# A change to a kernel

A Trainium2 kernel in raw Bass. Each change is traced through the code before it is run; then its result is given, and at the end why.

## The inputs

From the reference program:

~~~python
kernel_name = 'mk_perceiver_d1_seqx_r8_58e566'
~~~

The reference program's inputs, by name, type and shape:

~~~text
x: float32 [32, 64, 256]
ctx_2048: float32 [32, 1601, 256]
L0_xattn_wq: float32 [256, 256]
L0_xattn_bq: float32 [256]
L0_xattn_wkv: float32 [512, 256]
L0_xattn_bkv: float32 [512]
L0_xattn_wp: float32 [256, 256]
L0_xattn_bp: float32 [256]
L0_attn_x_proj_w: float32 [160, 256]
L0_attn_dt_proj_w: float32 [256, 128]
L0_attn_dt_proj_b: float32 [256]
L0_attn_A_log: float32 [256, 16]
L0_attn_D_param: float32 [256]
L0_ffn_gate_w: float32 [64, 256]
L0_ffn_w_gate: float32 [64, 96, 256]
L0_ffn_w_up: float32 [64, 96, 256]
L0_ffn_w_down: float32 [64, 256, 96]
~~~

## The kernel

This version passes the check below. Parts that the changes do not touch are left out, as marked.

~~~python
from contextlib import ExitStack
import numpy as np
import concourse.bass as bass
from concourse import mybir
F32 = mybir.dt.float32
F32R = mybir.dt.float32r
BF16 = mybir.dt.bfloat16
U32 = mybir.dt.uint32
ALU = mybir.AluOpType
ACT = mybir.ActivationFunctionType
AX = mybir.AxisListType
P = 128
B, N, D = 32, 64, 256
# ... lines 14 to 16 left out
TOK = B * N
PAIRS = TOK // P
HG = 8
STRIPS = 4
KT = (M + P - 1) // P
NS, R = 16, 128
E, TOPK, FF = 64, 8, 96
CAP = 2 * TOK * TOPK // E
CT = CAP // P
MAGIC = 12582912.0
EPS = 1e-5
STEPS = 4
SLOTS = STEPS * STRIPS
# ... lines 30 to 33 left out
ALL_STRIPS = PAIRS * SLOTS
CLEARS = 2 * SLOTS
Y_CLEARS = 16
XW = D + 2 * TOPK
# ... lines 38 to 43 left out
LAG = 4
LEAD = 6
OF = 4
# ... lines 47 to 66 stand in the diff
def in_flight(G):
    return [(G - 1 - k, k) for k in range(STRIPS) if 0 <= G - 1 - k < ALL_STRIPS]
def values_at(G):
    i, slot = divmod(G, SLOTS)
    if 2 <= slot <= 8 and i < PAIRS:
        return i, 1, slot - 2
    if slot >= 10 and i + 1 < PAIRS:
        return i + 1, 0, slot - 10
    if slot == 0 and 0 < i < PAIRS:
        return i, 0, len(V_UNITS) - 1
    return None
def small_at(G, place):
    i, slot = divmod(G, SLOTS)
    p = mixer_at(G)[0]
# ... lines 81 to 87 stand in the diff
            if 0 <= n < PAIRS * STEPS:
                jobs.append(("O", n))
# ... lines 90 to 95 stand in the diff
def jobs_at(G):
    turns = [("T", G, k) for k in range(STRIPS)] if 0 < G <= ALL_STRIPS else []
    v = [("V",) + values_at(G)] if values_at(G) else []
    keys = [("K", G + LEAD)] if G + LEAD < ALL_STRIPS else []
    if G % SLOTS in NO_VALUES:
# ... lines 101 to 104 left out
START = [("K", 0), ("K", 1), ("XQ", 0), ("K", 2), ("Q", 0), ("K", 3), ("K", 4), ("K", 5)]
JOBS = (START + [("V", 0, 0, unit) for unit in range(len(V_UNITS))]
        + [job for G in range(END) for job in jobs_at(G)])
# ... lines 108 to 119 left out
def part_at(G, at):
    i, slot = divmod(G, SLOTS)
    if slot not in at:
        return None
    ahead, c = at[slot]
    return (2 * i + ahead, c) if 2 * i + ahead < BATCHES else None
# ... lines 126 to 141 stand in the diff
    if isinstance(value, int) and value <= 0:
        return
    eng.wait_ge(sem, value)
class Chain:
    def __init__(self, eng, sem, turn, per, pause=None):
        self.eng, self.sem, self.base, self.per, self.n, self.pause = eng, sem, turn * per, per, 0, pause
    def __call__(self, ins):
        self.n += 1
        ins.then_inc(self.sem, 1)
        self.eng.wait_ge(self.sem, self.base + self.n)
    def carried(self, ins=None):
        if ins is not None:
            self(ins)
        self.n += 1
        self.eng.memset(self.pause, 0.0).then_inc(self.sem, 1)
    def end(self):
        assert self.n == self.per, self.n
def mixer_phase(nc, io, dram):
    with ExitStack() as ctx:
        def sb(name, shape, dt=F32):
            return ctx.enter_context(nc.sbuf_tensor("sb_" + name, shape, dt))
        def sem(name):
            return ctx.enter_context(nc.semaphore(name))
# ... lines 165 to 173 left out
        cols = sb("cols", [P, 2, DT])
# ... lines 175 to 181 left out
        before = sb("before", [P, P], BF16)
        ones = sb("ones", [P, P], BF16)
        iota_e = sb("iota_e", [P, E])
        pause, pause_q, pause_p = (sb(n, [P, 1]) for n in ("pause", "pause_q", "pause_p"))
        neg_half = sb("neg_half", [P, 1])
# ... lines 187 to 191 left out
        Q = [sb(f"Q{n}", [P, STRIPS, 2, 2, N]) for n in range(2)]
# ... lines 193 to 201 left out
        st = sb("st", [P, 64])
# ... lines 203 to 207 left out
        ln2T = sb("ln2T", [P, DT, P])
# ... lines 209 to 220 left out
        bx = sb("bx", [P, NS, P])
        wq_rows, wp_rows = (bx[:, n:n + 4, :].rearrange("p (k a) b -> p k (a b)", k=DT) for n in (4, 8))
        y = z
        x3 = x2
        row3 = sb("row3", [P, XW])
        ln3 = row3[:, 0:D]
        tokid = sb("tokid", [P, TOPK])
        none = sb("none", [P, 4 * XW])
        ln3T = oqT
        pr = sb("pr", [P, E])
        pr2 = sb("pr2", [P, E])
        sel = sb("sel", [P, E], BF16)
# ... lines 233 to 240 left out
        S = ctx.enter_context(nc.psum_tensor("S", [P, 2048], F32))
# ... lines 242 to 259 left out
        ring_full = sem("ring_full")
# ... lines 261 to 267 left out
        s_done = sem("s_done")
        max_done = sem("max_done")
        exp_done = sem("exp_done")
# ... lines 271 to 276 stand in the diff
        bc_out = sem("bc_out")
        b_in = sem("b_in")
        c_in = sem("c_in")
        x3_out = sem("x3_out")
        scattered = sem("scattered")
        idx_seen = sem("idx_seen")
        xe_clear = sem("xe_clear")
        none_up = sem("none_up")
# ... lines 285 to 291 stand in the diff
            (wkv_in[:], io["wkvT"].rearrange("(k p) o -> p k o", p=P)),
            (q_cols[:], io["bq"]), (k_cols[:], io["bk"]),
        )
        loads = (
# ... lines 296 to 299 left out
            (cols[:, 0, :], io["dtb"]), (cols[:, 1, :], io["Dp"]),
# ... lines 301 to 304 left out
        DTB, DP = range(2)
        scores_of = S[:].rearrange("p (c k) -> p c k", c=QUADS)[:, :, 0:CK]
        def step_of(n):
            j, s = divmod(n % SLOTS, STRIPS)
            return divmod(j, DT) + (s,)
        @block.sync
        def _(sp):
# ... lines 312 to 351 left out
            for G in range(END):
                i, slot = divmod(G, SLOTS)
# ... lines 354 to 357 left out
                if slot == 0 and cur:
                    deal_queries(i, 1)
                if slot == 12 and nxt:
# ... lines 361 to 363 left out
                elif G < CLEARS + Y_CLEARS:
                    clear_y(G - CLEARS)
                if slot == 0 and nxt:
                    sp.wait_ge(ring_full, full_at("XQ", i))
                    sp.dma_start(x_q[:], x_rows(i + 1)).then_inc(x_in, 16)
                if slot == 3 and 1 <= i <= PAIRS:
                    after(sp, dve_up, dve_at(i - 2, "X2"))
# ... lines 371 to 373 left out
                if m == 2 and p is not None:
                    sp.wait_ge(ring_free["dve"], free_at("xp", p))
                    sp.dma_start(dram["bc"], BCT[:]).then_inc(bc_out, 16)
                    sp.wait_ge(bc_out, 16 * (p + 1))
                    for part, landed in enumerate((b_in, c_in)):
# ... lines 379 to 386 stand in the diff
        @block.gpsimd
        def _(pool):
            pool.memset(ident[:], 0.0).then_inc(consts, 1)
# ... lines 390 to 392 left out
            pool.memset(neg_half[:], -0.5).then_inc(consts, 1)
            pool.iota(iota_e[:], [[1, E]], base=0, channel_multiplier=0,
                      allow_small_or_imprecise_dtypes=True).then_inc(consts, 1)
            pool.iota(base_e[:], [[CAP, E]], base=0, channel_multiplier=0,
# ... lines 397 to 410 left out
            def rstd_q(i):
                pool.wait_ge(var_up, i + 1)
                pool.tensor_tensor(st[:, 1:2], st[:, 0:1], neg_half[:], ALU.pow).then_inc(rstd_up, 1)
            def part_q(i):
# ... lines 415 to 419 left out
                pool.tensor_tensor(q_own[:], *of_heads, ALU.mult).then_inc(q_up, 1)
            def scan_input(p, unit):
                h, q = divmod(unit, NS // QS)
                if unit == 0:
                    pool.wait_ge(dve_up, dve_at(p, "U"))
                    pool.wait_ge(b_in, (p + 1) * 16)
                if h == 1:
                    pool.wait_ge(dve_y, p * UNITS + q + 1)
                mine = slice(q * QS, (q + 1) * QS)
                pool.tensor_tensor(bx[:, mine, :], u[:, h, :].unsqueeze(1).to_broadcast([P, QS, P]), BC[:, mine, :],
                                   ALU.mult).then_inc(pool_up, 1)
            def scatter(p, part):
                if p == 0 and part == 0:
                    pool.wait_ge(xe_clear, 16 * CLEARS)
                if part == 0:
                    pool.wait_ge(routed, p + 1)
                    pool.tensor_tensor(pause_p[:], neg_half[:], neg_half[:], ALU.add).then_inc(idx_seen, 1)
                    pool.wait_ge(idx_seen, p + 1)
                for t in range(part * TOPK // 4, (part + 1) * TOPK // 4):
                    pool.indirect_dma_start(
                        dram["xe"], bass.IndirectOffsetOnAxis(ap=sc_idx[:, t:t + 1], axis=0),
                        row3[:], None, bounds_check=E * CAP - 1, oob_is_err=False).then_inc(scattered, 16)
            rstd_q(0)
# ... lines 443 to 453 stand in the diff
                if prev and i < PAIRS:
                    for unit in range(UNITS // 2):
# ... lines 456 to 458 left out
                for part in range(4):
                    if ended and i != PAIRS:
                        scatter(i - 2, part)
                    if prev and i < PAIRS:
                        scan_input(i - 1, UNITS // 2 + part)
                if i == PAIRS:
                    for part in range(4):
                        scatter(i - 2, part)
            pool.wait_ge(scattered, 16 * TOPK * PAIRS)
        @block.tensor
        def _(pe):
            def take(*job):
                had = held_by(*job)
                if had is not None:
# ... lines 473 to 488 left out
            def q_mm(pair):
                W = take("Q", pair)
                pe.wait_ge(ring_free["dve"], free_at("XQ", pair))
# ... lines 492 to 517 left out
            def scores(n):
                half, g, s = step_of(n)
                if s == 0 and g == 0:
                    pe.wait_ge(q_in[half], 16 * QUADS * (n // SLOTS + 1))
# ... lines 522 to 538 left out
            def times_v(G):
                strips = in_flight(G)
                if G <= ALL_STRIPS:
                    pe.wait_ge(ring_free["act"], free_at("T", G, 0))
                    if (G - 1) % (2 * STRIPS) == 0:
                        pe.wait_ge(ring_free["dve"], free_at("V", (G - 1) // SLOTS, step_of(G - 1)[0], len(V_UNITS) - 1))
# ... lines 545 to 560 left out
            def turn_two(p, name, src, ready, value):
                W = take(name, p)
                pe.wait_ge(ready, value)
                for k in range(DT):
                    ins = pe.transpose(W[:, k * P:(k + 1) * P], src(k), ident[:])
                ins.then_inc(ring_full, 1)
            def rest(name, p):
# ... lines 568 to 575 left out
                if name == "ln2T":
                    turn_two(p, "ln2T", lambda k: ln2[:, k * P:(k + 1) * P], dve_up, dve_at(p, "LN2"))
                if name == "xp":
                    W = take("xp", p)
                    pe.wait_ge(ring_free["dve"], free_at("ln2T", p))
                    for k in range(DT):
                        pe.matmul(W[:, 0:P], xpT[:, k, 0:R], ln2T[:, k, :], start=(k == 0), stop=(k == DT - 1))
                    for k in range(DT):
                        ins = pe.matmul(W[0:2 * NS, P:2 * P], xpT[:, k, R:R + 2 * NS], ln2T[:, k, :],
# ... lines 585 to 589 left out
                    for h in range(DT):
                        ins = pe.matmul(W[:, h * P:(h + 1) * P], dpT[:, h * P:(h + 1) * P], dlT[:], start=True, stop=True)
                    ins.then_inc(ring_full, 1)
# ... lines 593 to 599 stand in the diff
                    for k in range(DT):
                        ins = pe.matmul(W[:, 0:E], ln3T[:, k, :], gateT[:, k, :], start=(k == 0), stop=(k == DT - 1))
# ... lines 602 to 608 stand in the diff
                h, q = divmod(unit, NS // QS)
                if unit == 0:
                    take("yT", LAST)
                W = ring[bank_of("yT", LAST)]
                pe.wait_ge(dve_y, LAST * UNITS + unit + 1)
                if q == 0:
                    pe.matmul(W[:, h * P:(h + 1) * P], y[:, h, :], ident[:], start=True, stop=False)
                for n in range(q * QS, (q + 1) * QS):
                    ins = pe.matmul(W[:, h * P:(h + 1) * P], bx[:, n, :], ident[:], start=False, stop=(n == NS - 1))
                if unit == UNITS - 1:
                    ins.then_inc(ring_full, 1)
                else:
                    ins.then_inc(y_mm, 1)
            turn_w(wq_rows, S, 1)
            pe.wait_ge(kv_in, 16 * len(kv_loads))
            for name, n in START:
                if name == "K":
                    k_mm(n)
                elif name == "XQ":
# ... lines 628 to 646 left out
            for G in range(END):
# ... lines 648 to 652 left out
                if G % SLOTS in NO_VALUES:
# ... lines 654 to 669 left out
                    small(G, 1)
                    if in_flight(G) and G <= ALL_STRIPS:
                        times_v(G)
# ... lines 673 to 681 stand in the diff
            def part_ctx(batch, c):
                act.wait_ge(ctx_in[c], 16 * (batch + 1))
                if batch > 0:
# ... lines 685 to 703 left out
            def soft(n):
# ... lines 705 to 707 left out
                slot = n % SLOTS
                act.activation(probs[n % 2][:].rearrange("p (c k) -> p c k", c=QUADS), scores_of, ACT.Exp, bias=negmax[:, slot:slot + 1],
                               accum_out=den[:, slot:slot + 1]).then_inc(exp_done, 1)
# ... lines 711 to 713 left out
                if s == 0 and n >= 2 * STRIPS:
                    act.wait_ge(ring_full, full_at("O", n // STRIPS - 2))
                act.activation(OT[n // STRIPS % 2][32 * s:32 * s + 32, :], O[32 * s:32 * s + 32, 0:P], ACT.Copy).then_inc(ot_up, 1)
# ... lines 717 to 723 stand in the diff
                    ins.then_inc(act_up, 1)
            act.wait_ge(kv_in, 16 * len(kv_loads))
            act.activation(wkv_hi[:], wkv_in[:], ACT.Copy).then_inc(wkv_hi_up, 1)
# ... lines 727 to 735 left out
            for G in range(END):
                p, m = mixer_at(G)
# ... lines 738 to 744 left out
                    turned(G, 0)
                    turned(G, 1)
                if part_at(G, PART_AT):
# ... lines 748 to 756 stand in the diff
                    act.wait_ge(dve_up, dve_at(p, "Z"))
                    act.activation(ez, negz, ACT.Exp).then_inc(act_up, 1)
                if strip and G % SLOTS not in NO_VALUES:
                    turned(G, 2)
                if m == 3 and p is not None:
                    act.wait_ge(dve_up, dve_at(p, "EZ"))
                    act.activation(lz, ez1, ACT.Ln).then_inc(act_up, 1)
                if strip:
# ... lines 765 to 774 stand in the diff
        @block.vector
        def _(dve):
            def scale_of(link, rows, s0):
                link(dve.tensor_reduce(st[:, s0:s0 + 1], rows, AX.X, ALU.max, apply_absolute_value=True))
                link(dve.tensor_scalar(st[:, s0:s0 + 1], st[:, s0:s0 + 1], 1.0 / 127.0, 1e-8, ALU.mult, ALU.max))
                link(dve.reciprocal(st[:, s0 + 1:s0 + 2], st[:, s0:s0 + 1]))
# ... lines 781 to 783 left out
            def rounded(link, out, rows, s0):
                link(dve.tensor_scalar(out, rows, st[:, s0 + 1:s0 + 2], MAGIC, ALU.mult, ALU.add))
                link(dve.tensor_scalar(out, out, MAGIC, 127.0, ALU.subtract, ALU.min))
                return dve.tensor_scalar(out, out, -127.0, st[:, s0:s0 + 1], ALU.max, ALU.mult)
            def moments(link, x, s0, bn0):
                link.carried(dve.bn_stats(st[:, bn0:bn0 + 6], x))
                link(dve.bn_aggr(st[:, bn0 + 6:bn0 + 8], st[:, bn0:bn0 + 6]))
                return dve.tensor_scalar(st[:, s0:s0 + 1], st[:, bn0 + 7:bn0 + 8], EPS, None, ALU.add)
            def bank(*job):
                return ring[bank_of(*job)]
            dve.memset(S[:, 512 * (QUADS - 1) + CK_LAST:512 * (QUADS - 1) + CK], LOWEST).then_inc(lowest, 1)
# ... lines 795 to 813 left out
            def moments_q(pair):
                link = Chain(dve, dve_q, pair, Q_LINKS, pause_q[:])
                dve.wait_ge(x_in, 16 * (pair + 1))
                moments(link, x_q[:], 0, 32).then_inc(var_up, 1)
# ... lines 818 to 824 left out
            def x_up(pair):
                dve.wait_ge(ring_full, full_at("XQ", pair))
                dve.tensor_copy(xqT[:].rearrange("p k t -> p (k t)"), bank("XQ", pair)[:, 0:D]).then_inc(ring_free["dve"], 1)
            def q_out(pair):
                dve.wait_ge(ring_full, full_at("Q", pair))
                after(dve, q_up, pair)
                for g in range(DT):
                    ins = dve.tensor_scalar(q_f[:, :, g, :], bank("Q", pair)[:, g * P:(g + 1) * P].rearrange("p (b n) -> p b n", b=2),
                                            q_cols[:, g:g + 1], DH ** -0.5, ALU.add, ALU.mult)
                ins.then_inc(ring_free["dve"], 1)
                dve.wait_ge(ring_free["dve"], free_at("Q", pair))
                dve.memset(pause_q[:], 0.0).then_inc(q_f_up, 1)
            def part_low(batch, c):
                dve.wait_ge(ctx_hi_up, batch * QUADS + c + 1)
                own = slice(c * CK, (c + 1) * CK)
                dve.tensor_tensor(ctx_lo[:, :, own], ctx_t[:, :, own], ctx_hi[:, :, own].bitcast(F32), ALU.subtract).then_inc(ctx_lo_up, 1)
            def v_up(pair, b, unit):
# ... lines 842 to 846 left out
                dve.tensor_copy(V[b][0:keys_in(tiles[-1]), tiles[0]:tiles[-1] + 1, :].rearrange("p t d -> p (t d)"),
                                bank("V", pair, b, unit)[0:keys_in(tiles[-1]), 0:len(tiles) * D]).then_inc(ring_free["dve"], 1)
            def strip_max(n):
                slot = n % SLOTS
                dve.wait_ge(s_done, n + 1)
                dve.tensor_reduce(negmax[:, slot:slot + 1], scores_of, AX.XY, ALU.max, negate=True).then_inc(max_done, 1)
            def norm_o(step):
# ... lines 854 to 858 left out
                dve.reciprocal(rd, den[:, STRIPS * j:STRIPS * (j + 1)]).then_inc(dve_o, 1)
                dve.wait_ge(dve_o, step + 1)
                dve.wait_ge(ring_full, full_at("O", step))
                for h in range(2):
                    rows = slice(h * N, (h + 1) * N)
                    ins = dve.tensor_tensor(
                        o_tok[b * N:(b + 1) * N, g * P:(g + 1) * P].rearrange("n (s h d) -> n s h d", h=2, d=DH)[:, :, h, :],
                        W[rows, 0:P].rearrange("n (s h d) -> n s h d", h=2, d=DH)[:, :, h, :],
                        rd[rows, :].unsqueeze(2).to_broadcast([N, STRIPS, DH]), ALU.mult)
                ins.then_inc(ring_free["dve"], 1)
            def copy_out(name, p, dst):
                dve.wait_ge(ring_full, full_at(name, p))
                dve.tensor_copy(dst, bank(name, p)[:, 0:D]).then_inc(ring_free["dve"], 1)
            def scan_unit(p, unit, link):
                h, q = divmod(unit, NS // QS)
                mine = bx[:, q * QS:(q + 1) * QS, :]
                dve.wait_ge(act_up, act_at(p, "AB" + UNIT_NAMES[unit]))
                link(dve.memset(abar[q].rearrange("p n (b t) -> p n b t", b=2)[:, :, :, 0:1], 0.0))
# ... lines 877 to 886 stand in the diff
                own = slice(q * QS, (q + 1) * QS)
                mine = bx[:, own, :]
                flat = mine.rearrange("p n t -> p (n t)")
                if unit == 0:
                    dve.wait_ge(dve_up, dve_at(LAST, "U"))
                    for k in range(DT):
                        dve.tensor_scalar(y[:, k, :], ln2T[:, k, :], cols[:, DP, k:k + 1], None, ALU.mult)
                    dve.wait_ge(b_in, (LAST + 1) * 16)
                if h == 1:
                    dve.wait_ge(y_mm, q + 1)
                dve.tensor_tensor(mine, u[:, h, :].unsqueeze(1).to_broadcast([P, QS, P]), BC[:, own, :], ALU.mult).then_inc(last_in, 1)
                dve.wait_ge(act_up, act_at(LAST, "AB" + UNIT_NAMES[unit]))
# ... lines 899 to 922 stand in the diff
                if m == 3:
                    W = bank("dt", p)
                    dve.wait_ge(ring_full, full_at("dt", p))
                    link(dve.tensor_scalar(z[:, 0, :], W[:, 0:P], cols[:, DTB, 0:1], None, ALU.add))
                    dve.tensor_scalar(z[:, 1, :], W[:, P:2 * P], cols[:, DTB, 1:2], None, ALU.add).then_inc(ring_free["dve"], 1)
                    dve.wait_ge(ring_free["dve"], free_at("dt", p))
                    up(dve.scalar_tensor_tensor(negz, z[:], -1.0, z[:], ALU.mult, ALU.min))
                if m == 13:
                    after(dve, x3_out, 16 * p)
# ... lines 932 to 938 stand in the diff
                    dve.wait_ge(act_up, act_at(p, "PROBS"))
                    link(dve.reciprocal(st[:, 26:27], st[:, 25:26]))
                    link.carried(dve.tensor_scalar(pr[:], pr[:], st[:, 26:27], None, ALU.mult))
# ... lines 942 to 948 stand in the diff
                    link(dve.tensor_tensor(oq[:], o_tok[:], bv_row[:], ALU.add))
                    up(quantise(link, oq[:], oq[:], 4))
                if m == 1:
                    dve.wait_ge(xr_in, 16 * (p + 1))
                    link(dve.tensor_tensor(x_res[:], x_res[:], bp_row[:], ALU.add))
                    if p == LAST:
                        early_route.append(route_begin(LAST - 1))
                    after(dve, x3_out, 16 * p)
                    dve.wait_ge(ring_full, full_at("proj", p))
                    dve.tensor_tensor(x2[:], bank("proj", p)[:, 0:D], x_res[:], ALU.add).then_inc(ring_free["dve"], 1)
                    dve.wait_ge(ring_free["dve"], free_at("proj", p))
                    up(dve.bn_stats(st[:, 40:46], x2[:]))
                    dve.wait_ge(dve_up, dve_at(p, "X2"))
                    link.carried()
                    link(dve.bn_aggr(st[:, 46:48], st[:, 40:46]))
                    up(dve.tensor_scalar(st[:, 8:9], st[:, 47:48], EPS, None, ALU.add))
                    dve.wait_ge(pool_up, pool_at(p, "R2"))
                    up(dve.tensor_scalar(ln2[:], x2[:], st[:, 46:47], st[:, 9:10], ALU.subtract, ALU.mult))
                if m == 2:
                    after(dve, bc_out, 16 * p)
                    if p == LAST:
                        route_end(LAST - 1, early_route[0])
                    W = bank("xp", p)
                    dve.wait_ge(ring_full, full_at("xp", p))
                    link(dve.tensor_copy(dlT[:], W[:, 0:P]))
                    dve.tensor_copy(BCT[:], W[0:2 * NS, P:2 * P]).then_inc(ring_free["dve"], 1)
                if m == 3:
                    dve.wait_ge(act_up, act_at(p, "EXPZ"))
                    up(dve.tensor_scalar(ez1, ez, 1.0, None, ALU.add))
                    dve.wait_ge(dve_up, dve_at(p, "EZ"))
                    link(dve.scalar_tensor_tensor(negz, ez1, 1.0, ez, ALU.subtract, ALU.subtract))
                    dve.wait_ge(act_up, act_at(p, "LNZ"))
                    link(dve.tensor_tensor(negz, lz, negz, ALU.subtract))
                    link(dve.scalar_tensor_tensor(dt_[:], z[:], 0.0, negz, ALU.max, ALU.add))
                    up(dve.tensor_tensor(u[:], dt_[:], ln2T[:], ALU.mult))
# ... lines 984 to 993 stand in the diff
                    W = bank("pos", p)
                    dve.wait_ge(ring_full, full_at("pos", p))
# ... lines 996 to 1001 stand in the diff
                                                ALU.mult, accum_out=slot_[:, t:t + 1])
            def route_begin(p):
                link = Chain(dve, dve_r, p, ROUTE_LINKS)
# ... lines 1005 to 1009 left out
            def route_end(p, link):
                link(dve.scalar_tensor_tensor(pos, idx, -float(CAP), slot_, ALU.mult, ALU.add))
                link(dve.tensor_scalar(ok, pos, float(CAP), None, ALU.is_lt))
                link(dve.tensor_tensor(scores_all[:, bass.ds(p * TOPK, TOPK)], top[:], ok, ALU.mult))
                link(dve.tensor_scalar(row3[:, D:D + TOPK], idx, 1.0, None, ALU.add))
                link(dve.tensor_scalar(row3[:, D + TOPK:XW], tokid[:], float(p * P * TOPK), None, ALU.add))
                link(dve.tensor_scalar(out_, ok, -float(2 * E * CAP), float(2 * E * CAP), ALU.mult, ALU.add))
                dve.tensor_tensor(out_, out_, slot_, ALU.add).then_inc(dve_r, 1)
                dve.wait_ge(dve_r, p * ROUTE_LINKS + ROUTE_LINKS)
# ... lines 1019 to 1025 left out
            dve.tensor_tensor(wkv_lo[:], wkv_in[:], wkv_hi[:].bitcast(F32), ALU.subtract).then_inc(wkv_lo_up, 1)
# ... lines 1027 to 1034 left out
            for name, n in START:
                if name == "XQ":
                    x_up(0)
                if name == "Q":
# ... lines 1039 to 1047 left out
            for G in range(END):
                i, slot = divmod(G, SLOTS)
                p, m = mixer_at(G)
                mix, nxt = p is not None, i + 1 < PAIRS
                v = values_at(G)
                for job in small_at(G, 0) if slot in FREED_FIRST else []:
                    if job[0] == "O":
                        norm_o(job[1])
                    if job[0] == "oqT":
# ... lines 1057 to 1103 stand in the diff
        def sb(name, shape, dt=F32):
            return ctx.enter_context(nc.sbuf_tensor("sb_" + name, shape, dt))
        def sem(name):
            return ctx.enter_context(nc.semaphore(name))
        X3_AT = E // 2
# ... lines 1109 to 1114 left out
        place = sb("place", [P, CT])
# ... lines 1116 to 1126 left out
        G = ctx.enter_context(nc.psum_tensor("G", [P, CAP], F32))
        U = ctx.enter_context(nc.psum_tensor("U", [P, CAP], F32))
# ... lines 1129 to 1157 left out
        def _(sp):
# ... lines 1159 to 1171 left out
            for e in range(E):
# ... lines 1173 to 1175 left out
                if e == X3_AT:
                    sp.dma_start(dram["x3_sb"][:], dram["x3"].rearrange("(i p) d -> p i d", p=P)).then_inc(dram["x3_in"], 16)
                load_d(e)
        @block.gpsimd
        def _(pool):
# ... lines 1181 to 1192 left out
            for n in range(DEEP):
                pool.wait_ge(y_out[n], rows_out(E))
# ... lines 1195 to 1264 left out
        def _(dve):
            def split(e):
                dve.wait_ge(w_hi_up, e + 1)
                dve.tensor_tensor(w_lo[e % 2][:], wgu[e % 2][:], w_hi[e % 2][:].bitcast(F32), ALU.subtract).then_inc(w_lo_up, 1)
# ... lines 1269 to 1272 left out
            def split_down(e):
# ... lines 1274 to 1276 left out
                dve.tensor_tensor(hid_lo[e % 2][:], hid[:], hid_hi[e % 2][:].bitcast(F32), ALU.subtract).then_inc(down_lo_up, 1)
            def find_places(e):
                dve.wait_ge(x_in[e % 2], in_count(e))
                dve.scalar_tensor_tensor(match[:], xg[e % 2][:, :, D:D + TOPK], float(e + 1), xg[e % 2][:, :, D + TOPK:XW],
                                         ALU.is_equal, ALU.mult).then_inc(match_up, 1)
                dve.wait_ge(match_up, e + 1)
                dve.tensor_reduce(place[:], match[:], AX.X, ALU.add).then_inc(place_sum, 1)
# ... lines 1284 to 1286 left out
                dve.tensor_scalar(places[e % PLACES][:], place[:], float(NO_PLACE), None, ALU.add).then_inc(places_up, 1)
# ... lines 1288 to 1290 left out
            for e in range(E):
# ... lines 1292 to 1294 left out
                dve.tensor_tensor(hid[:], U[0:FF, :], sg[:], ALU.mult).then_inc(hid_up, 1)
# ... lines 1296 to 1300 left out
def combine_phase(nc, io, dram, out):
    with ExitStack() as ctx:
        def sb(name, shape, dt=F32):
            return ctx.enter_context(nc.sbuf_tensor("sb_" + name, shape, dt))
        def sem(name):
            return ctx.enter_context(nc.semaphore(name))
# ... lines 1307 to 1353 left out
        def _(sp):
# ... lines 1355 to 1365 left out
            for n in range(DEEP):
                sp.wait_ge(o_out[n], 16 * (PAIRS // DEEP))
        @block.vector
        def _(dve):
            dve.wait_ge(dram["x3_in"], 16)
            for i in range(PAIRS):
                n, turn = i % DEEP, i // DEEP + 1
                dve.wait_ge(y_in[n], 16 * turn)
                for t in range(HERE):
                    dve.scalar_tensor_tensor(acc[:, i, :], rows[n][:, t, :], score(i, t), acc[:, i, :],
                                             ALU.mult, ALU.add).then_inc(acc_up, 1)
                    dve.wait_ge(acc_up, i * STEPS_HERE + t + 1)
                dve.wait_ge(sum_up, i + 1)
                dve.tensor_tensor(acc[:, i, :], summed[i % 2][:], acc[:, i, :], ALU.add).then_inc(acc_up, 1)
def perceiver(nc, ins, out):
    with ExitStack() as ctx:
        dram = {
            "bc": nc.dram_tensor("bc_scratch", (2 * NS, P), F32).ap(),
            "x3": nc.dram_tensor("x3_scratch", (TOK, D), F32).ap(),
            "xe": nc.dram_tensor("xe_scratch", (E * CAP, XW), F32).ap(),
            "y": nc.dram_tensor("y_scratch", (TOK * TOPK, D), F32).ap(),
            "scores_sb": ctx.enter_context(nc.sbuf_tensor("scores_all", [P, PAIRS * TOPK], F32)),
# ... lines 1388 to 1393 left out
def laid_out(inputs):
    a = {k: np.asarray(v) for k, v in inputs.items()}
    def cols(v):
# ... lines 1397 to 1417 left out
    arrays, ins = {}, {}
# ... lines 1419 to 1421 left out
        ins[name] = nc.dram_tensor(name, a.shape, mybir.dt.from_np(a.dtype), kind="ExternalInput").ap()
# ... lines 1423 to 1426 left out
~~~

## The check

Each version is built for the chip and then run in the instruction-level simulator with its race detector on. The run must end, and the outputs must be finite and agree with the reference within bounds. A version can fail by a data race, a semaphore race, a deadlock, NaN or inf, wrong values, a read of memory that it has not written, or a refusal by the build. The simulator fills memory that was never written with NaN and refuses most reads of bytes that still belong to an earlier tile.

## Change 1, to the kernel above

~~~diff
--- before.py
+++ after.py
@@ -47,20 +47,27 @@
 BATCHES = B
 PART_AT = {1: (1, 0), 2: (1, 1), 3: (1, 2), 4: (1, 3), 7: (2, 0), 8: (2, 1), 10: (2, 2), 11: (2, 3)}
 LOAD_AT = {2: (2, 0), 3: (2, 1), 4: (2, 2), 5: (2, 3), 8: (3, 0), 9: (3, 1), 11: (3, 2), 12: (3, 3)}
-END = SLOTS * (PAIRS + 1) + LAG
+LATE = 2
+END = SLOTS * (PAIRS + 1) + LAG + LATE
 FREED_FIRST = (5, 10)
 LAST = PAIRS - 1
 MIX = {(4, 0): ["O3"], (5, 0): ["oqT"], (5, 1): ["proj"], (6, 0): ["ln2T"], (6, 1): ["xp"], (7, 0): ["dt"],
-       (9, 0): ["XQ"], (9, 2): ["Q"], (10, 0): ["O0"], (14, 0): ["O1"], (1, 0): ["yT"],
-       (2, 0): ["O2", "ln3T"], (2, 1): ["logits"], (3, 2): ["pos"]}
+       (9, 0): ["XQ"], (9, 2): ["Q"], (10, 0): ["O0"], (14, 0): ["O1"], (2, 0): ["O2"], (3, 0): ["yT"],
+       (4, 1): ["ln3T"], (4, 2): ["logits"], (5, 2): ["pos"]}
+LATE_NAMES = ("yT", "ln3T", "logits", "pos")
 QS = NS // 4
 UNITS = 2 * NS // QS
-FIRST_DECAY = 4
-SUMMED_LATE = (0, 1, 2)
+UNIT_AT = (5, 6, 8, 9, 11, 12, 13, 14)
 def mixer_at(G):
     i, slot = divmod(G, SLOTS)
     p, m = (i - 1, slot - LAG) if slot >= LAG else (i - 2, slot - LAG + SLOTS)
     return (p, m) if 0 <= p < PAIRS else (None, m)
+def late_at(G):
+    p, m = mixer_at(G - LATE)
+    return (p, m) if m > 12 else (None, m)
+def unit_at(G, ahead=0):
+    p, m = mixer_at(G)
+    return (p, UNIT_AT.index(m + ahead)) if p is not None and m + ahead in UNIT_AT else (None, None)
 def group(n, k):
     first = sum(WIDTHS[(n + 1 + j) % STRIPS] for j in range(k))
     return range(first, first + WIDTHS[(n + 1 + k) % STRIPS])
@@ -81,7 +88,9 @@
     jobs = []
     names = MIX.get((slot, place), [])
     if i == PAIRS and slot in (3, 4) and place == 0:
-        names = ["O3"] if slot == 3 else []
+        names = ["O3", "yT"] if slot == 3 else []
+    if i == PAIRS and slot == 5 and place > 0:
+        names = ["pos", "proj"] if place == 1 else []
     for name in names:
         if name in ("O0", "O1", "O2", "O3"):
             n = (i if name in ("O0", "O1") else i - 1) * STEPS + int(name[1])
@@ -90,6 +99,9 @@
         elif name in ("XQ", "Q"):
             if i + 1 < PAIRS:
                 jobs.append((name, i + 1))
+        elif name in LATE_NAMES:
+            if late_at(G)[0] is not None:
+                jobs.append((name, late_at(G)[0]))
         elif p is not None:
             jobs.append((name, p))
     return jobs
@@ -126,16 +138,18 @@
 def multiplied_at(n, t):
     return next(n + 1 + k for k in range(STRIPS) if t in group(n, k))
 UNIT_NAMES = [f"{u // 4}{u % 4}" for u in range(8)]
-DVE_ORDER = (["OQ", "X2", "V2", "LN2", "Z", "EZ", "U"] + ["S" + u for u in UNIT_NAMES] + ["V3", "LN3", "LOGITS", "SEL"])
+DVE_ORDER = ["OQ", "X2", "V2", "LN2", "Z", "EZ", "U"]
+SCAN_ORDER = ["S" + u for u in UNIT_NAMES]
+LATE_ORDER = ["V3", "LN3", "LOGITS", "SEL"]
 ACT_ORDER = ["EXPZ", "LNZ"] + ["AB" + u for u in UNIT_NAMES] + ["PROBS"]
 POOL_ORDER = ["R2"] + ["BX" + u for u in UNIT_NAMES] + ["R3"]
 Q_LINKS = 9
-B_LINKS, ROUTE_LINKS = 58, 9
+B_LINKS, ROUTE_LINKS = 54, 9
 def in_order(order):
     def at(i, name):
         return i * len(order) + order.index(name) + 1
     return at
-dve_at, act_at, pool_at = (in_order(o) for o in (DVE_ORDER, ACT_ORDER, POOL_ORDER))
+dve_at, scan_at, routed_at, act_at, pool_at = (in_order(o) for o in (DVE_ORDER, SCAN_ORDER, LATE_ORDER, ACT_ORDER, POOL_ORDER))
 def keys_in(t):
     return min(P, MC - t * P)
 def after(eng, sem, value):
@@ -271,6 +285,8 @@
         pv_done = sem("pv_done")
         ot_up = sem("ot_up")
         dve_up = sem("dve_up")
+        scan_up = sem("scan_up")
+        late_up = sem("late_up")
         act_up = sem("act_up")
         pool_up = sem("pool_up")
         routed = sem("routed")
@@ -285,7 +301,8 @@
         y_clear = sem("y_clear")
         y_mm = sem("y_mm")
         last_in = sem("last_in")
-        dve_w, dve_q, dve_o, dve_b, dve_y, dve_r = (sem(f"dve_{n}") for n in ("w", "q", "o", "b", "y", "r"))
+        dve_w, dve_q, dve_o, dve_y, dve_r = (sem(f"dve_{n}") for n in ("w", "q", "o", "y", "r"))
+        dve_b = [sem(f"dve_b{n}") for n in range(2)]
         block = ctx.enter_context(nc.Block())
         wq_load = (wq_rows, io["wq"].rearrange("(k p) i -> p k i", p=P))
         kv_loads = (
@@ -379,8 +396,9 @@
                         own = slice(part * NS, (part + 1) * NS)
                         sp.dma_start(BC[:, own, :].rearrange("p n t -> p (n t)"),
                                      dram["bc"][own, :].rearrange("n t -> (n t)").partition_broadcast(P)).then_inc(landed, 16)
+                p, m = late_at(G)
                 if m == 13 and p is not None:
-                    sp.wait_ge(dve_up, dve_at(p, "LN3"))
+                    sp.wait_ge(late_up, routed_at(p, "LN3"))
                     sp.dma_start(dram["x3"][bass.ds(p * P, P), :], x3[:]).then_inc(x3_out, 16)
             sp.wait_ge(x3_out, 16 * PAIRS)
             sp.wait_ge(y_clear, 16 * Y_CLEARS)
@@ -443,11 +461,11 @@
             part_q(0)
             for i in range(PAIRS + 2):
                 ended, prev, nxt = i >= 2, 1 <= i <= PAIRS, i + 1 < PAIRS
-                if ended:
-                    pool.wait_ge(dve_up, dve_at(i - 2, "V3"))
-                    pool.tensor_tensor(st[:, 17:18], st[:, 16:17], neg_half[:], ALU.pow).then_inc(pool_up, 1 if i - 2 < LAST else 1 + UNITS)
                 if nxt:
                     rstd_q(i + 1)
+                if ended:
+                    pool.wait_ge(late_up, routed_at(i - 2, "V3"))
+                    pool.tensor_tensor(st[:, 17:18], st[:, 16:17], neg_half[:], ALU.pow).then_inc(pool_up, 1 if i - 2 < LAST else 1 + UNITS)
                 if prev:
                     pool.wait_ge(dve_up, dve_at(i - 1, "V2"))
                     pool.tensor_tensor(st[:, 9:10], st[:, 8:9], neg_half[:], ALU.pow).then_inc(pool_up, 1)
@@ -593,7 +611,7 @@
                 if name == "yT" and p < LAST:
                     turn_two(p, "yT", lambda k: y[:, k, :], dve_y, (p + 1) * UNITS)
                 if name == "ln3T":
-                    turn_two(p, "ln3T", lambda k: row3[:, k * P:(k + 1) * P], dve_up, dve_at(p, "LN3"))
+                    turn_two(p, "ln3T", lambda k: row3[:, k * P:(k + 1) * P], late_up, routed_at(p, "LN3"))
                 if name == "logits":
                     W = take("logits", p)
                     pe.wait_ge(ring_free["dve"], free_at("ln3T", p))
@@ -602,7 +620,7 @@
                     ins.then_inc(ring_full, 1)
                 if name == "pos":
                     W = take("pos", p)
-                    pe.wait_ge(dve_up, dve_at(p, "SEL"))
+                    pe.wait_ge(late_up, routed_at(p, "SEL"))
                     pe.matmul(W[:, 0:E], before[:], sel[:], start=True, stop=True)
                     pe.matmul(W[:, E:2 * E], ones[:], sel[:], start=True, stop=True).then_inc(ring_full, 1)
             def last_sums(unit):
@@ -673,9 +691,9 @@
                 if G + LEAD < ALL_STRIPS:
                     k_mm(G + LEAD)
                 small(G, 1 if G % SLOTS in NO_VALUES else 2)
-                p, m = mixer_at(G)
-                if p == LAST and 0 <= m - FIRST_DECAY - 1 < UNITS:
-                    last_sums(m - FIRST_DECAY - 1)
+                p, unit = unit_at(G)
+                if p == LAST:
+                    last_sums(unit)
         @block.scalar
         def _(act):
             act.preload_act_table_set("natural_log_exp_and_others")
@@ -717,7 +735,10 @@
             def decay(p, unit, part):
                 h, q = divmod(unit, NS // QS)
                 if part == 0:
-                    act.wait_ge(dve_up, dve_at(p, "U" if h == 0 else "S" + UNIT_NAMES[unit - 4]))
+                    if h == 0:
+                        act.wait_ge(dve_up, dve_at(p, "U"))
+                    else:
+                        act.wait_ge(scan_up, scan_at(p, "S" + UNIT_NAMES[unit - 4]))
                 for n in range(part * QS // 2, (part + 1) * QS // 2):
                     ins = act.activation(abar[q][:, n, :], dt_[:, h, :], ACT.Exp, scale=A[:, h, q * QS + n:q * QS + n + 1])
                 if part == 1:
@@ -748,9 +769,9 @@
                     part_ctx(*part_at(G, PART_AT))
                 if strip and G % SLOTS in NO_VALUES:
                     turned(G, 2)
-                scanned = p is not None and 0 <= m - FIRST_DECAY < UNITS
-                if scanned:
-                    decay(p, m - FIRST_DECAY, 0)
+                scanned = unit_at(G, 1)
+                if scanned[0] is not None:
+                    decay(*scanned, 0)
                 if G < ALL_STRIPS:
                     soft(G)
                 if m == 3 and p is not None:
@@ -765,10 +786,11 @@
                     turned(G, 3)
                 if G + LEAD < ALL_STRIPS:
                     k_up(G + LEAD)
-                if scanned:
-                    decay(p, m - FIRST_DECAY, 1)
+                if scanned[0] is not None:
+                    decay(*scanned, 1)
+                p, m = late_at(G)
                 if m == 14 and p is not None:
-                    act.wait_ge(dve_up, dve_at(p, "LOGITS"))
+                    act.wait_ge(late_up, routed_at(p, "LOGITS"))
                     act.wait_ge(ring_free["dve"], free_at("logits", p))
                     act.activation(pr[:], pr2[:], ACT.Exp, bias=st[:, 24:25], accum_out=st[:, 25:26])\
                        .then_inc(act_up, 1)
@@ -877,10 +899,10 @@
                 dve.wait_ge(pool_up, pool_at(p, "BX" + UNIT_NAMES[unit]))
                 flat = mine.rearrange("p n t -> p (n t)")
                 dve.tensor_tensor_scan(flat, abar[q].rearrange("p n t -> p (n t)"), flat, 0.0,
-                                       ALU.mult, ALU.add).then_inc(dve_up, 1)
+                                       ALU.mult, ALU.add).then_inc(scan_up, 1)
                 if unit == 0:
                     dve.wait_ge(c_in, (p + 1) * 16)
-                dve.wait_ge(dve_up, dve_at(p, "S" + UNIT_NAMES[unit]))
+                dve.wait_ge(scan_up, scan_at(p, "S" + UNIT_NAMES[unit]))
                 link(dve.tensor_tensor(mine, mine, BC[:, NS + q * QS:NS + (q + 1) * QS, :], ALU.mult))
             def last_unit(unit):
                 h, q = divmod(unit, NS // QS)
@@ -899,24 +921,29 @@
                 dve.memset(abar[q].rearrange("p n (b t) -> p n b t", b=2)[:, :, :, 0:1], 0.0).then_inc(last_in, 1)
                 dve.wait_ge(last_in, 2 * unit + 2)
                 dve.tensor_tensor_scan(flat, abar[q].rearrange("p n t -> p (n t)"), flat, 0.0,
-                                       ALU.mult, ALU.add).then_inc(dve_up, 1)
+                                       ALU.mult, ALU.add).then_inc(scan_up, 1)
                 if unit == 0:
                     dve.wait_ge(c_in, (LAST + 1) * 16)
-                dve.wait_ge(dve_up, dve_at(LAST, "S" + UNIT_NAMES[unit]))
+                dve.wait_ge(scan_up, scan_at(LAST, "S" + UNIT_NAMES[unit]))
                 dve.tensor_tensor(mine, mine, BC[:, NS + q * QS:NS + (q + 1) * QS, :], ALU.mult).then_inc(dve_y, 1)
             def sum_unit(p, unit, link):
                 h, q = divmod(unit, NS // QS)
-                mine = bx[:, q * QS:(q + 1) * QS, :]
-                link(dve.tensor_tensor(mine[:, 0:2, :], mine[:, 0:2, :], mine[:, 2:4, :], ALU.add))
-                link(dve.tensor_tensor(mine[:, 0, :], mine[:, 0, :], mine[:, 1, :], ALU.add))
-                if q == 0:
-                    dve.scalar_tensor_tensor(y[:, h, :], ln2T[:, h, :], cols[:, DP, h:h + 1], mine[:, 0, :], ALU.mult, ALU.add)\
-                       .then_inc(dve_y, 1)
+                if q % 2 == 0:
+                    return
+                both = bx[:, (q - 1) * QS:q * QS, :]
+                link(dve.tensor_tensor(both, both, bx[:, q * QS:(q + 1) * QS, :], ALU.add))
+                link(dve.tensor_tensor(both[:, 0:2, :], both[:, 0:2, :], both[:, 2:4, :], ALU.add))
+                link(dve.tensor_tensor(both[:, 0, :], both[:, 0, :], both[:, 1, :], ALU.add))
+                if q == 1:
+                    dve.scalar_tensor_tensor(y[:, h, :], ln2T[:, h, :], cols[:, DP, h:h + 1], both[:, 0, :], ALU.mult, ALU.add)\
+                       .then_inc(dve_y, 2)
                 else:
-                    dve.wait_ge(dve_y, p * UNITS + unit)
-                    dve.tensor_tensor(y[:, h, :], y[:, h, :], mine[:, 0, :], ALU.add).then_inc(dve_y, 1)
+                    dve.wait_ge(dve_y, p * UNITS + unit - 1)
+                    dve.tensor_tensor(y[:, h, :], y[:, h, :], both[:, 0, :], ALU.add).then_inc(dve_y, 2)
             def up(ins):
                 ins.then_inc(dve_up, 1)
+            def up_late(ins):
+                ins.then_inc(late_up, 1)
             def rest_a(p, m, link):
                 if m == 2:
                     copy_out("ln2T", p, ln2T[:].rearrange("p k t -> p (k t)"))
@@ -932,7 +959,7 @@
                     dve.wait_ge(ring_full, full_at("yT", p))
                     dve.tensor_tensor(x3[:], bank("yT", p)[:, 0:D], x2[:], ALU.add).then_inc(ring_free["dve"], 1)
                     dve.wait_ge(ring_free["dve"], free_at("yT", p))
-                    up(moments(link, x3[:], 16, 48))
+                    up_late(moments(link, x3[:], 16, 48))
                 if m == 14:
                     copy_out("ln3T", p, ln3T[:].rearrange("p k t -> p (k t)"))
                 if m == 15:
@@ -942,7 +969,7 @@
                     link.carried(dve.max(top[:], pr[:]))
                     link.carried(dve.max_index(topi[:], top[:], pr[:]))
                     link(dve.match_replace(pr2[:], top[:], pr[:], -1.0))
-                    up(dve.tensor_scalar(sel[:], pr2[:], 0.0, None, ALU.is_lt))
+                    up_late(dve.tensor_scalar(sel[:], pr2[:], 0.0, None, ALU.is_lt))
             def rest_b(p, m, link):
                 if m == 0:
                     dve.wait_ge(ring_free["dve"], free_at("O", p * STEPS + 3))
@@ -984,10 +1011,10 @@
                 if m == 13:
                     dve.wait_ge(pool_up, pool_at(p, "R3"))
                     after(dve, scattered, 16 * TOPK * p)
-                    up(dve.tensor_scalar(ln3, x3[:], st[:, 54:55], st[:, 17:18], ALU.subtract, ALU.mult))
+                    up_late(dve.tensor_scalar(ln3, x3[:], st[:, 54:55], st[:, 17:18], ALU.subtract, ALU.mult))
                 if m == 14:
                     dve.wait_ge(ring_full, full_at("logits", p))
-                    up(dve.tensor_reduce(st[:, 24:25], bank("logits", p)[:, 0:E], AX.X, ALU.max, negate=True))
+                    up_late(dve.tensor_reduce(st[:, 24:25], bank("logits", p)[:, 0:E], AX.X, ALU.max, negate=True))
                     dve.tensor_copy(pr2[:], bank("logits", p)[:, 0:E]).then_inc(ring_free["dve"], 1)
             def rest_c(p, m, link):
                 if m == 15:
@@ -996,6 +1023,7 @@
                     link(dve.tensor_tensor(slotv[:], W[:, 0:E], base_e[:], ALU.add))
                     dve.tensor_tensor(base_e[:], W[:, E:2 * E], base_e[:], ALU.add).then_inc(ring_free["dve"], 1)
             early_route = []
+            links = {}
             idx, slot_, pos, ok, out_ = (topf[:, n, :] for n in range(5))
             def find_slot(t):
                 return dve.scalar_tensor_tensor(junk[:, t, :], iota_e[:], idx[:, t:t + 1], slotv[:], ALU.is_equal,
@@ -1057,47 +1085,52 @@
                         copy_out("oqT", p, oqT[:].rearrange("p k t -> p (k t)"))
                 if G < ALL_STRIPS:
                     strip_max(G)
-                if m == 0:
-                    link = Chain(dve, dve_b, p, B_LINKS, pause[:]) if mix else None
+                if mix and m == 0:
+                    links[p] = Chain(dve, dve_b[p % 2], p // 2, B_LINKS, pause[:])
+                lp, lm = late_at(G)
+                up_p, unit = unit_at(G)
                 for job in small_at(G, 0) if slot not in FREED_FIRST else []:
                     if job[0] == "O":
                         norm_o(job[1])
                 if slot == 9 and nxt:
                     x_up(i + 1)
-                if mix and m < 15:
-                    rest_a(p, m, link)
+                if lp is not None and lm < 14:
+                    rest_a(lp, lm, links[lp])
+                if mix and m < 13:
+                    rest_a(p, m, links[p])
                 if v:
                     v_up(*v)
                 if slot == 8 and 2 <= i < PAIRS:
                     route_end(i - 2, route_link)
-                if mix and m == 15:
-                    rest_a(p, m, link)
-                if mix:
-                    rest_b(p, m, link)
-                    if p == LAST and 0 <= m - FIRST_DECAY - 1 < UNITS:
-                        last_unit(m - FIRST_DECAY - 1)
-                    elif 0 <= m - FIRST_DECAY - 1 < UNITS:
-                        scan_unit(p, m - FIRST_DECAY - 1, link)
-                        if m - FIRST_DECAY - 1 not in SUMMED_LATE:
-                            sum_unit(p, m - FIRST_DECAY - 1, link)
+                if lp is not None and lm >= 14:
+                    rest_a(lp, lm, links[lp])
+                if lp is not None:
+                    rest_b(lp, lm, links[lp])
+                if lp is not None and i == PAIRS:
+                    rest_c(lp, lm, links[lp])
+                if mix and m < 13:
+                    rest_b(p, m, links[p])
+                if up_p == LAST:
+                    last_unit(unit)
+                elif up_p is not None:
+                    scan_unit(up_p, unit, links[up_p])
+                    sum_unit(up_p, unit, links[up_p])
                 if slot == 6 and 2 <= i < PAIRS:
                     route_link = route_begin(i - 2)
                 if slot == 9 and nxt:
                     q_out(i + 1)
                 if part_at(G, PART_AT):
                     part_low(*part_at(G, PART_AT))
-                if mix:
-                    if p < LAST and m - FIRST_DECAY - 1 in SUMMED_LATE:
-                        sum_unit(p, m - FIRST_DECAY - 1, link)
-                    rest_c(p, m, link)
+                if lp is not None and i != PAIRS:
+                    rest_c(lp, lm, links[lp])
                 if slot == 1 and nxt:
                     q_link = moments_q(i + 1)
                 if slot == 2 and nxt:
                     norm_q(i + 1, q_link)
                 if slot == 4 and nxt:
                     round_q(q_link)
-                if mix and m == 15 and p < LAST:
-                    link.end()
+                if lp is not None and lm == 15 and lp < LAST:
+                    links[lp].end()
             route_end(PAIRS - 1, route_begin(PAIRS - 1))
 def expert_phase(nc, io, dram):
     with ExitStack() as ctx:
~~~

### Trace

1. The diff, hunk by hunk.
- Schedule: `LATE = 2`, `END` +2, `yT/ln3T/logits/pos` move to slots 3, 4, 4, 5; `UNIT_AT`, `late_at` and `unit_at` are new.
- `small_at`: extra cases at `i == PAIRS`; late names take `late_at`.
- Orders: `DVE_ORDER` splits into three; `B_LINKS` 58 to 54.
- Semaphores: `scan_up`, `late_up`, and `dve_b` becomes a pair.
- SP: the x3 store waits `late_up`. Pool: `rstd_q(i+1)` goes ahead of R3.
- PE: `ln3T` and `pos` wait `late_up`; `last_sums` follows `unit_at`.
- ACT: decay and PROBS follow the new helpers.
- DVE: scans increment `scan_up`; `sum_unit` works on pairs; the main loop is rearranged.

2. Helper arithmetic. `late_at(G)` is `mixer_at(G-2)` with m > 12, so late m = 13, 14, 15 fall in slots 3, 4, 5. At G = 0, `divmod(-2, 16)` gives (-1, 14), p = -2, hence None. LAST = 15 has late work at i = 17, slots 3 to 5, G = 275 to 277; `END` = 16*17+4+2 = 278 covers it. Units sit at m 5, 6, 8, 9, 11, 12, 13, 14: slots 9, 10, 12, 13, 15, 0, 1, 2. All of them precede yT at slot 3.

3. Semaphore totals. `up` is left on OQ, X2, V2, LN2, Z, EZ, U: seven, as `DVE_ORDER` has. `up_late` is on V3 (`rest_a` 13), LN3 (`rest_b` 13), LOGITS (`rest_b` 14), SEL (`rest_a` 15): four, in that order. Scans give eight per pair, `last_unit` included. For ACT, PROBS(p) at slot 4 precedes EXPZ(p+1) at slot 7, so `ACT_ORDER` still matches the issue order. Pool gives R2, eight BX, R3; for LAST, R2 gives 1 and R3 gives 1 + 8, total 10. The counts agree.

4. Link count. Old sums: 2 links on each of 8 units, 16. New: 3 links on units 1, 3, 5, 7, 12. 58 - 4 = 54, so `assert self.n == self.per` holds. Each parity of `dve_b` has base `(p // 2) * 54`, so p = 0 and p = 2 use bases 0 and 54 on the same semaphore; p = 1 uses the other. Two chains live together at slots 4 and 5. Do both leave unordered writes to `pause`? Each printed `carried` is followed, inside its own chain, by a link whose wait covers the memset, before the other chain runs. Closed.

5. `dve_y` by hand, p = 0: unit 1 brings 2, unit 3 waits `unit - 1` = 2 and brings 4, unit 5 brings 6, unit 7 waits 6 and brings 8. Pool at h = 1 waits 1, 2, 3, 4 for units 4 to 7. Unit 4 overwrites block 0: the value 1 is met only at 2, after the y operation that reads `both` = block 0. Unit 5 (block 1) waits 2, after the add that read block 1. Units 6 and 7 are met at 4, after blocks 2 and 3 were read. Can Pool and DVE wait on each other? Unit 6 needs unit 3's sum, which needs only BX03; no cycle. At p = 15 the base is 120, and `last_unit` still adds one per unit while PE waits 121 to 128.

6. bx for the next pair: Pool unit 0 waits U(p+1). DVE passes `ring_full` of yT(p) first, which PE issues after `dve_y` = 8(p+1). So every read of bx and y by pair p is over. y is also `z`, written at slot 7, after yT. abar[0] at unit 0 likewise waits U; at unit 4 it waits S00 on `scan_up`.

7. Aliases across the overlap. `ln3T = oqT`: ln3T is copied at slot 4, read by logits, and oqT(p+1) is copied at slot 5. DVE waits `full_at("logits", p)` in `rest_b` at slot 4, so PE has read it. `x3 = x2`: the sum is written at slot 3, LN3 reads it, the store follows LN3, and X2(p+1) at slot 5 waits `x3_out` for 16*(p+1). The LN3 read is finished because the ln3T transpose waits LN3 and DVE waits that transpose. `st` columns: late 16, 17, 24 to 26, 48 to 55; slots 4 and 5 of the next pair use 4 onward, 8, 9, 40 to 47. The extent of quantise from column 4 is in lines left out; its printed helpers touch two columns.

8. Ring order. DVE frees through one counter, so its order must match JOBS. The body that joins the jobs is partly left out; ln2T and xp show that place 0 precedes V, and V precedes place 1. Slot 3: yT, V; DVE runs `rest_a` with lm < 14 before `v_up`. Slot 4: O3, V, ln3T, logits; DVE does norm_o, v_up, rest_a 14, rest_b 14. Slot 5: oqT, V, proj, pos; DVE takes proj in `rest_b(p, 1)` and pos in the later `rest_c`. At i = 16: O3 then yT at slot 3; at slot 5 oqT, pos, proj, with `rest_c` ahead of `rest_b` because i == PAIRS. That also puts slotv ahead of `route_begin(LAST - 1)`. All match.

9. yT of LAST is taken at slot 9 of i = 16, though JOBS lists it at slot 3 of i = 17. Could its bank wait for a job not yet issued? After dt at slot 7, i = 16 has no keys, values or O jobs (O0 would be n = 64), and T ended at G = 256. yT is next after dt, so its holder has been issued and `ring_full` stays in order.

10. Deadlock over PROBS: ACT waits LOGITS at the end of slot 4, after its turns and `k_up(G + LEAD)`, so PE can reach logits. DVE needs PROBS only at slot 5. Pool now needs `moments_q(i+1)` at slot 1 before V3 at slot 3; the old order would have held back `norm_q` at slot 2. SP waits LN3 at slot 3, and what DVE needs there was loaded in earlier slots.

11. Forecast. No fault follows from the printed lines. The riskiest access is Pool's rewrite of bx blocks 0 and 1 at units 4 and 5, while pair sums use them; `.then_inc(dve_y, 2)` after the y operation closes it. Aliases among the lines left out remain as doubt. The version should pass, sums differing only by fp32 order.

Verdict before the run: it passes the check (chance of passing: 82 in 100).

### Result

The version passed the check.

## Why change 1 passed

A near version failed with a data race:

~~~text
RaceCondition: Single-core race (core 0)
READ(sb_x2) without proper synchronization with prior op WRITE(sb_x2) which is DVE instruction #2618, but this READ is only synchronized with DVE instructions through #2617.
Prior Instruction I-30996 : DVE TensorTensor wait:S[ring_full]>=1736 out=[dt.float32@sb_x2_set:[[256, 128], [1, 256]]] in=[dt.float32@W1_set:[[512, 128], [1, 256]], dt.float32@sb_x_res_set:[[256, 128], [1, 256]]] op=AluOpType.add  update:S[ring_free_dve]++1
Current Instruction I-30998 : DVE BNStats wait:S[ring_free_dve]>=456 out=[dt.float32@sb_st_set+40:[[64, 128], [1, 6]]] in=[dt.float32@sb_x2_set:[[256, 128], [1, 256]]]  update:S[dve_up]++1
~~~

From that version to this one:

~~~diff
--- before.py
+++ after.py
@@ -90,4 +90,6 @@
     if i == PAIRS and slot in (3, 4) and place == 0:
         names = ["O3", "yT"] if slot == 3 else []
+    if i == PAIRS and slot == 5 and place > 0:
+        names = ["pos", "proj"] if place == 1 else []
     for name in names:
         if name in ("O0", "O1", "O2", "O3"):
~~~

The easiest place to break is slot 5 of `i == PAIRS`. There `rest_c` for pair 14 runs before `rest_b` for pair 15, since `route_begin(LAST - 1)` inside it comes after the slot values. So DVE releases `pos` first and `proj` second, through one counter, `ring_free["dve"]`, whose targets `free_at` takes from the job order.

The added hunk names `["pos", "proj"]` at place 1 and nothing at place 2, so the numbering agrees with DVE. Without it `MIX` lists `proj` at (5, 1) and `pos` at (5, 2). Then the wait `free_at("proj", p)` is 456 in the message, a value that the `pos` release already brings, likely the `base_e` update. The x2 add is the next increment, so `bn_stats` reads `sb_x2` while synchronised only through #2617, with the write at #2618: the pair the message names.

The deciding rule comes from the code: a counted release stands for a job only if the consumer releases in job order. The Trainium skill's Vector engine page says that back-to-back Vector work does not make a read after write safe, so that near version could read stale x2 on the chip; not run there.

The trace in hindsight. The forecast was right. Step 8 decided it: it states that DVE's releases must match the job order, and finds "at slot 5 oqT, pos, proj" with `rest_c` ahead of `rest_b`, which is the hunk the near version lacks. Step 11 ranked the `bx` rewrite riskiest; the near run shows the release order to be the place that broke. Steps 7 and 9 leaned on left-out lines, the extent of `quantise` and the ring's `held_by`; step 8 also read the joining of jobs from what ln2T and xp showed. The pass settles these three for the simulator.

To carry over. When a change reorders consumers that release ring banks through one counted semaphore, compare the release order with the job order in every slot, the special last iterations included, since a swapped pair lets a wait pass one release early.
